# A change to a kernel

A Trainium2 kernel in raw Bass. Each change is traced through the code before it is run; then its result is given, and at the end why.

## The inputs

The reference program's inputs, by name, type and shape:

~~~text
x: float32 [4, 256, 128]
ctx_1024: float32 [4, 256, 128]
L0_attn_Wq: float32 [128, 128]
L0_attn_Wk: float32 [128, 128]
L0_attn_Wv: float32 [128, 128]
L0_attn_Wo: float32 [128, 128]
L0_xattn_W_kv: float32 [128, 256]
L0_xattn_W_q: float32 [128, 128]
L0_xattn_W_proj: float32 [128, 128]
L0_xattn_b_proj: float32 [128]
L0_ffn_gate_w: float32 [128, 8]
L0_ffn_w1: float32 [8, 128, 512]
L0_ffn_b1: float32 [8, 512]
L0_ffn_w2: float32 [8, 512, 128]
L0_ffn_b2: float32 [8, 128]
~~~

## The kernel

This version passes the check below. Parts that the changes do not touch are left out, as marked.

~~~python
from contextlib import ExitStack
import concourse.bass as bass
from concourse import mybir
ALU = mybir.AluOpType
ACT = mybir.ActivationFunctionType
AX_X = mybir.AxisListType.X
F32 = mybir.dt.float32
BF16 = mybir.dt.bfloat16
U32 = mybir.dt.uint32
NB, S, D = 4, 256, 128
P = 128
NT = S // P
NH, HD = 16, 8
NG, GH = 4, 4
NE, TOPK, FF = 8, 2, 512
NC = FF // P
NPART = 3
BLOCK = NPART * HD
ROWS = NPART * BLOCK
NFILL = NPART * NPART
MAXROW = ROWS
VW = 32
VC = HD + 1
SCALE = float(HD) ** -0.5
EPS = 1e-5
NHID = 4
UP_EARLY = 8
WARM = 16
MASKED = -2.0 ** 100
FFN_STEPS = ((-11, "u0"), (-10, "u1"), (-9, "u2"), (-8, "u3"), (-4, "u4"), (-3, "u5"), (-2, "u6"), (-1, "u7"),
             (1, "g0 g1"), (2, "d0 g2 d1"), (3, "d2 g3"), (4, "g4 g5 d3 d4"), (5, "s0 g6 g7 d5"), (6, "u8 d6"),
             (8, "d7 u9 d8"), (9, "s1 u10 d9 u11 d10 d11 s2"),
             (10, "u12 u13 d12 u14 d13 u15 d14 d15 s3"))
LAG = 11
NJOB = 2 * NB
GRP_UNITS = (3, 4)
def plan():
    extra = {}
    def put(half, *step):
        extra.setdefault(half, []).append(step)
    start = [("ln_stats", 0, 0), ("ln_apply", 0, 0), ("ln_turn", 0, 0), ("ln_stats", 0, 1), ("ln_apply", 0, 1),
             ("ln_stats", 0, 2), ("ln_stats", 0, 3), ("constants", 0, 0), ("qk_self", 0, 0), ("ln_turn", 0, 1),
             ("qk_cast", 0, 0), ("qk_self", 0, 1), ("ln_apply", 0, 2), ("ln_apply", 0, 3), ("stack_fill", 0, 0),
             ("stack_fill", 0, 1), ("keep_warm", 0, 0)]
    put(0, "ln_turn", 0, 2)
    put(1, "ln_turn", 0, 3)
    put(1, "qk_self", 0, 2)
    put(2, "ctx_turn", 1, 0)
    put(2, "v_self", 0, 0)
    put(3, "k_cross", 1, 0)
    put(3, "ctx_turn", 1, 1)
    put(4, "k_cross", 1, 1)
    put(4, "v_cross", 1, 0)
    put(5, "qk_self", 0, 3)
    put(5, "v_cross", 1, 1)
    put(6, "ctx_turn", 1, 2)
    put(7, "k_cross", 1, 2)
    put(7, "ctx_turn", 1, 3)
    put(8, "k_cross", 1, 3)
    put(9, "v_cross", 1, 2)
    put(10, "v_cross", 1, 3)
    for b, half in ((2, 7), (3, 12)):
        put(half, "stack_write", 0, b)
        put(half + 1, "stack_read", 0, b)
    for b in range(NB):
        put(16 + 3 * b, "k_split", 1, b)
        put(17 + 3 * b, "stack_write_k", 1, b)
    for b in range(1, NB):
        put(8 * b + 1, "v_self", 0, b)
    for j in range(NJOB):
        s, b = divmod(j, NB)
        n = 2 * NG * j
        put(n + 2 * NG, "max_rows", s, b)
        m = n + LAG + 10
        put(m, "o_turn", s, b)
        put(m + 1, "o_back", s, b)
        put(m + 2, "o_proj", s, b)
        put(m + 2, "ln_stats", s + 1, b)
        put(m + 3, "ln_apply", s + 1, b)
# ... lines 80 to 88 left out
    last = 2 * NG * NJOB + LAG
    for half, names in FFN_STEPS:
# ... lines 91 to 98 left out
    order = list(start)
    for half in range(last + 24):
        units = []
        for kind, m in (("scores_max", half), ("scores_exp", half - LAG)):
# ... lines 103 to 105 left out
                units += [(u - 2 * h, (kind, s, b, n % NG, u)) for u in range(2 * h, min(2 * h + 2, GRP_UNITS[s]))]
        order += [step for _, step in sorted(units, key=lambda unit: unit[0])]
        n, h = divmod(half - LAG - 2, 2)
        if 0 <= n < NJOB * NG:
            order.append(("values", *divmod(n // NG, NB), n % NG, h))
        order += extra.get(half, [])
    uses = {"ln_turn": 1, "qk_self": 1, "v_self": 1, "ctx_turn": 1, "k_cross": 1, "v_cross": 1, "q_cross": 1,
            "max_rows": 1, "o_turn": 2, "o_back": 1, "o_proj": 1, "route": 1}
    count, total, steps = [0, 0], 0, []
    a_unit = b_unit = 0
    norms = {}
    for kind, s, b, *g in order:
        misc = []
        first_qk = kind == "qk_self" and b < 2
        for _ in range(0 if first_qk else uses.get(kind, 0)):
            bank = total % 2
            count[bank] += 1
            misc.append((bank, count[bank]))
            total += 1
        st = dict(kind=kind, s=s, b=b, g=g[0] if g else 0, u=g[1] if len(g) > 1 else 0, misc=misc, unit=0,
                  norm=norms.get(kind, 0))
# ... lines 127 to 135 left out
def a_units_until(job):
    return sum(NG * GRP_UNITS[j // NB] for j in range(job + 1))
def b_units_until(group):
    return sum(GRP_UNITS[n // (NG * NB)] for n in range(group + 1))
def build(nc, x, ctx_in, w_self, w_cross, b_proj, rope, gate_w, w1_biases, w2, out):
    steps, a_total, b_total = plan()
    use = {(st["kind"], st["s"], st["b"]): st["misc"] for st in steps if st["misc"]}
    scratch = nc.dram_tensor("scratch", [2, NB, 2, NPART, P, S], BF16).ap()
    with ExitStack() as ctx:
        def sb(name, shape, dt=F32):
            return ctx.enter_context(nc.sbuf_tensor(name, shape, dt))
        def sem(name):
            return ctx.enter_context(nc.semaphore(name))
        def sems(name, n=NB):
            return [sem(f"{name}{i}") for i in range(n)]
        res = sb("res", [P, NB, NT, D])
        ctx_tok = sb("ctx_tok", [P, NB, NT, D])
        wQK = sb("wQK", [P, 2, D])
# ... lines 154 to 159 left out
        ident16 = sb("ident16", [P, P], BF16)
        mask16 = sb("mask16", [P, GH, P], BF16)
        mask16T = sb("mask16T", [P, GH, P], BF16)
        ones = sb("ones", [P, P])
        neg_half = sb("neg_half", [P, NT])
        euler = sb("euler", [P, NE])
# ... lines 166 to 169 left out
        xnT = sb("xnT", [P, NB, S])
        ctxT = sb("ctxT", [P, NB, S])
        rot = sb("rot", [P, 2, 2, 2, S])
        kc = sb("kc", [P, NB, S])
        hid = sb("hid", [P, NHID, NC, S])
        parts = hid[:, 0:3].rearrange("p n c t -> p (n c t)").bitcast(BF16).rearrange(
            "p (b w i t) -> p b w i t", b=NB, w=2, i=NPART)
        parts_ctx = sb("parts_ctx", [P, NB, NPART, S], BF16)
        stackQ = sb("stackQ", [MAXROW + 2, NB, NH, S], BF16)
        stackK = sb("stackK", [MAXROW + 2, NB, NH, S], BF16)
        ones16 = sb("ones16", [P, S], BF16)
        V = sb("V", [P, 2, NB, NT, NH, VC])
        negmax = sb("negmax", [P, NB, NH, NT])
        maxT = sb("maxT", [NT * NH, NB, 2, P], BF16)
        E = sb("E", [P, 3, GH, NT, S])
# ... lines 185 to 192 left out
        NW = 6
        w1s = sb("w1s", [P, NW, FF + NC])
        w2s = sb("w2s", [P, NW, NC, D])
        psA = ctx.enter_context(nc.psum_tensor("psA", [P, 2, 512], F32))
        psB = ctx.enter_context(nc.psum_tensor("psB", [P, 2, 512], F32))
        psV = ctx.enter_context(nc.psum_tensor("psV", [P, 2, 512], F32))
        psM = ctx.enter_context(nc.psum_tensor("psM", [P, 2, 512], F32))
        def up_bank(q):
            if q < UP_EARLY:
                return psA[:, q % 2]
            return (psA[:, 0], psA[:, 1], psB[:, 0], psB[:, 1])[(q - UP_EARLY) % 4]
        def sum_bank(b):
            return psV[:, b % 2]
        x_in, ctx_loaded = sems("x_in"), sem("ctx_loaded")
        wQK_in, wVO_in, wC_in, rope_in = sem("wQK_in"), sem("wVO_in"), sem("wC_in"), sem("rope_in")
        gate_in, bproj_in = sem("gate_in"), sem("bproj_in")
        ident_set, consts, v_init, v_zeroed = sem("ident_set"), sem("consts"), sem("v_init"), sem("v_zeroed")
        ones16_set, ones_in = sem("ones16_set"), sem("ones_in")
        misc_full, misc_taken = sems("misc_full", 2), sems("misc_taken", 2)
        var_ready, rstd_ready, xn_ready = sem("var_ready"), sem("rstd_ready"), sem("xn_ready")
        parts_k_self, parts_q_self = sems("parts_k_self"), sems("parts_q_self")
        scr_k_self, scr_q_self = sems("scr_k_self"), sems("scr_q_self")
        parts_k, parts_q, scr_k = sems("parts_k"), sems("parts_q"), sems("scr_k")
        rope_first, qk_full = sem("rope_first"), sem("qk_full")
        first_sum, first_rest = sem("first_sum"), sem("first_rest")
        q_in, k_in, maxrow_in = sems("q_in"), sems("k_in"), sems("maxrow_in")
        a_full, a_taken = sem("a_full"), sem("a_taken")
        b_full, b_taken = sem("b_full"), sem("b_taken")
# ... lines 221 to 224 left out
        b2_in, bias2_added = sems("b2_in"), sem("bias2_added")
        w1_in, w2_in, w2_scaled = sems("w1_in", NW), sems("w2_in", NW), sem("w2_scaled")
        up_full, gelu_done, down_done = sem("up_full"), sem("gelu_done"), sem("down_done")
        up_taken, y_taken = sem("up_taken"), sem("y_taken")
        stored = sem("stored")
        dve_own, pool_own = sem("dve_own"), sem("pool_own")
        block = ctx.enter_context(nc.Block())
        @block.sync
        def _(sp):
            for b in range(NB):
                sp.dma_start(res[:, b], x[b].rearrange("(t p) d -> p t d", p=P)).then_inc(x_in[b], 16)
                if b == 0:
                    sp.dma_start(wQK[:, :, :], w_self[:, 0:2, :]).then_inc(wQK_in, 16)
                    sp.dma_start(rope_sb[:, :, :], rope).then_inc(rope_in, 16)
            sp.dma_start(ctx_tok[:, :, :, :],
                         ctx_in.rearrange("b (t p) d -> p (b t) d", p=P)).then_inc(ctx_loaded, 16)
            sp.dma_start(wVO[:, :, :], w_self[:, 4:6, :]).then_inc(wVO_in, 16)
            sp.dma_start(wC[:, :, :], w_cross).then_inc(wC_in, 16)
            sp.dma_start(gate_sb[:, :], gate_w).then_inc(gate_in, 16)
            sp.dma_start(bproj[:, :], b_proj.partition_broadcast(P)).then_inc(bproj_in, 16)
            def write_parts(s, b, which, src, done):
                sp.dma_start(scratch[s, b, which].rearrange("i p t -> p i t"), src).then_inc(done, 16)
            def read_q(s, b):
                src = scratch[s, b, 0]
                thrice = bass.AP(src.tensor, src.offset, [[NH * S, NPART * HD], [0, NPART], [1, NH * S]])
                sp.dma_start(stackQ[0:ROWS, b], thrice).then_inc(q_in[b], 16)
            def fill_k(b, i, r, ready):
                sp.wait_ge(ready, r + 1)
                sp.dma_start(stackK[i * BLOCK + r:(i + 1) * BLOCK:NPART, b], parts[:, b, 1, r]).then_inc(k_in[b], 16)
            def fill_q(b, i, r, ready):
                sp.wait_ge(ready, i + 1)
                sp.dma_start(stackQ[i * BLOCK + r:(i + 1) * BLOCK:NPART, b], parts[:, b, 0, i]).then_inc(q_in[b], 16)
            def read_k(s, b):
                src = scratch[s, b, 1]
                by_part = bass.AP(src.tensor, src.offset, [[NH * S, HD], [P * S, NPART], [1, NH * S]])
                for i in range(NPART):
                    r = i * NPART * HD
                    sp.dma_start(stackK[r:r + NPART * HD, b], by_part).then_inc(k_in[b], 16)
            sp.wait_ge(ones16_set, 1)
            for i in range(2):
                half = ones16[i * P // 2:(i + 1) * P // 2, :]
                sp.dma_start(stackK[MAXROW + i:MAXROW + i + 1].rearrange("o b h t -> o (b h) t"),
                             half).then_inc(ones_in, 16)
            for st in steps:
                kind, s, b = st["kind"], st["s"], st["b"]
                if kind == "stack_fill" and s == 0:
                    for r in range(NPART):
                        for i in range(NPART):
                            fill_k(b, i, r, parts_k_self[b])
                if kind == "stack_fill" and (s == 1 or b > 0):
                    for i in range(NPART):
                        for r in range(NPART):
                            fill_q(b, i, r, parts_q[b] if s == 1 else parts_q_self[b])
                if kind == "stack_write" and s == 0:
                    sp.wait_ge(parts_k_self[b], NPART)
                    write_parts(0, b, 1, parts[:, b, 1], scr_k_self[b])
                    sp.wait_ge(parts_q_self[b], NPART)
                    write_parts(0, b, 0, parts[:, b, 0], scr_q_self[b])
                if kind == "stack_read" and s == 0:
                    sp.wait_ge(scr_k_self[b], 16)
                    read_k(s, b)
                    sp.wait_ge(scr_q_self[b], 16)
                    read_q(s, b)
                if kind == "stack_write_k":
                    sp.wait_ge(parts_k[b], NPART)
                    write_parts(s, b, 1, parts_ctx[:, b], scr_k[b])
                if kind == "stack_read_k":
                    sp.wait_ge(b_full, b_units_until(NG * (b + 1) - 1))
                    sp.wait_ge(scr_k[b], 16)
                    read_k(s, b)
                if kind == "max_rows":
                    sp.wait_ge(misc_taken[st["misc"][0][0]], st["misc"][0][1])
                    for i in range(2):
                        sp.dma_start(stackQ[MAXROW + i:MAXROW + i + 1, b].rearrange("o h (t q) -> o (h t) q", t=NT),
# ... lines 299 to 322 left out
        def _(pool):
            own = [0]
            def then(ins):
                own[0] += 1
                ins.then_inc(pool_own, 1)
                pool.wait_ge(pool_own, own[0])
            def split(src, dst, ready):
                pool.tensor_copy(dst[:, 0], src).then_inc(ready, 1)
                pool.wait_ge(ready, 1)
                then(pool.tensor_tensor(src, src, dst[:, 0], ALU.subtract))
                pool.tensor_copy(dst[:, 1], src).then_inc(ready, 1)
                pool.wait_ge(ready, 2)
                pool.tensor_tensor(dst[:, 2], src, dst[:, 1], ALU.subtract).then_inc(ready, 1)
            def constants():
                pool.memset(euler[:, :], 2.718281828459045).then_inc(consts, 1)
                then(pool.memset(ident16[:, :], 0.0))
                pool.affine_select(out=ident16[:, :], in_=ident16[:, :], compare_op=ALU.not_equal, fill=1.0, base=0,
                                   pattern=[[-1, P]], channel_multiplier=1).then_inc(consts, 1)
                for m, sign in ((mask16, 1), (mask16T, -1)):
                    then(pool.memset(m[:, :, :], 0.0))
                    pool.affine_select(out=m[:, :, :], in_=m[:, :, :], compare_op=ALU.is_ge, fill=MASKED, base=0,
                                       pattern=[[0, GH], [-sign, P]], channel_multiplier=sign).then_inc(consts, 1)
            then(pool.memset(neg_half[:, :], -0.5))
            then(pool.memset(ident[:, :], 0.0))
            pool.affine_select(out=ident[:, :], in_=ident[:, :], compare_op=ALU.not_equal, fill=1.0, base=0,
                               pattern=[[-1, P]], channel_multiplier=1).then_inc(ident_set, 1)
            pool.memset(ones16[:, :], 1.0).then_inc(ones16_set, 1)
            pool.memset(V[:, :, :, :, :, HD:VC].rearrange("p w b t h o -> p (w b t) (h o)"), 1.0).then_inc(v_init, 1)
            pool.memset(ones[:, :], 1.0).then_inc(consts, 1)
            def rsqrt_var(n, b):
                pool.wait_ge(var_ready, n + 1)
                then(pool.tensor_scalar(rstd[:, b, :], mv[:, b, :, 1], EPS, None, ALU.add))
                pool.tensor_tensor(rstd[:, b, :], rstd[:, b, :], neg_half[:, :], ALU.pow).then_inc(rstd_ready, 1)
                pool.wait_ge(rstd_ready, n + 1)
            for st in steps:
                kind, s, b, g, misc = st["kind"], st["s"], st["b"], st["g"], st["misc"]
                if kind == "ln_stats":
                    rsqrt_var(st["norm"], b)
                if kind == "constants":
                    constants()
                if kind == "qk_self" and b >= 2:
                    for bank, k in misc:
                        pool.wait_ge(misc_taken[bank], k)
                    for w, ready in ((1, parts_k_self[b]), (0, parts_q_self[b])):
                        cs, sn = rot[:, b % 2, 0, w], rot[:, b % 2, 1, w]
                        then(pool.tensor_tensor(cs, cs, sn, ALU.add))
                        split(cs, parts[:, b, w], ready)
                if kind == "q_cross":
                    if b == 0:
# ... lines 372 to 376 left out
                if kind == "k_split":
                    for bank, k in use[("k_cross", s, b)]:
                        pool.wait_ge(misc_taken[bank], k)
                    split(kc[:, b], parts_ctx[:, b], parts_k[b])
                if kind == "route":
                    bank, k = misc[0]
                    pool.wait_ge(misc_taken[bank], k)
                    pool.tensor_tensor(small[:, b, 1, 0:1], euler[:, 0:1], small[:, b, 0, 0:1],
                                       ALU.pow).then_inc(probs_ready, 1)
# ... lines 386 to 394 left out
        def _(dve):
            own = [0]
            def then(ins):
                own[0] += 1
                ins.then_inc(dve_own, 1)
                dve.wait_ge(dve_own, own[0])
            def split(src, dst, ready):
                dve.tensor_copy(dst[:, 0], src).then_inc(ready, 1)
                dve.wait_ge(ready, 1)
                then(dve.tensor_tensor(src, src, dst[:, 0], ALU.subtract))
                dve.tensor_copy(dst[:, 1], src).then_inc(ready, 1)
                dve.wait_ge(ready, 2)
                dve.tensor_tensor(dst[:, 2], src, dst[:, 1], ALU.subtract).then_inc(ready, 1)
            def rope_terms(bank, out, sem_done):
                h = P // 2
                raw = bank.rearrange("p (w t) -> p w t", w=2)
                cos = rope_sb[:, 0:1, :].to_broadcast([P, 2, S])
                dve.tensor_tensor(out[:, 0], raw, cos, ALU.mult)
                dve.tensor_tensor(out[0:h, 1], raw[h:P], rope_sb[0:h, 1:2, :].to_broadcast([h, 2, S]), ALU.mult)
                dve.tensor_tensor(out[h:P, 1], raw[0:h], rope_sb[h:P, 1:2, :].to_broadcast([h, 2, S]),
                                  ALU.mult).then_inc(sem_done, 1)
            dve.memset(psV[:, :, :], 0.0).then_inc(v_zeroed, 1)
            for st in steps:
# ... lines 418 to 429 left out
                if kind == "ln_apply":
                    dve.wait_ge(rstd_ready, st["norm"] + 1)
                    for t in range(NT):
                        last = dve.tensor_scalar(xn[:, b, t, :], res[:, b, t, :], mv[:, b, t, 0:1], rstd[:, b, t:t + 1],
                                                 ALU.subtract, ALU.mult)
                    last.then_inc(xn_ready, 1)
                if kind == "qk_self":
                    if b < 2:
                        if b == 0:
                            dve.wait_ge(rope_in, 16)
                        dve.wait_ge(qk_full, b + 1)
                        rope_terms(psB[:, b], rot[:, b], rope_first)
                        dve.wait_ge(rope_first, b + 1)
                        if b == 0:
                            both = ((1, parts_k_self[b]), (0, parts_q_self[b]))
                            for w, ready in both:
                                dve.tensor_tensor(rot[:, b, 0, w], rot[:, b, 0, w], rot[:, b, 1, w],
                                                  ALU.add).then_inc(first_sum, 1)
# ... lines 448 to 456 left out
                                                  ALU.subtract).then_inc(ready, 1)
                            continue
                        for w, ready in ((1, parts_k_self[b]), (0, parts_q_self[b])):
                            cs = rot[:, b, 0, w]
                            then(dve.tensor_tensor(cs, cs, rot[:, b, 1, w], ALU.add))
                            split(cs, parts[:, b, w], ready)
                    else:
                        bank, k = misc[0]
                        dve.wait_ge(misc_full[bank], k)
                        dve.wait_ge(parts_q_self[b - 2], NPART)
                        rope_terms(psM[:, bank], rot[:, b % 2], misc_taken[bank])
                if kind == "q_cross":
                    bank, k = misc[0]
                    dve.wait_ge(misc_full[bank], k)
                    qq, dst = rot[:, b % 2, 0, 0], parts[:, b, 0]
                    dve.tensor_copy(dst[:, 0], psM[:, bank, 0:S]).then_inc(parts_q[b], 1)
                    dve.wait_ge(parts_q[b], 1)
                    dve.tensor_tensor(qq, psM[:, bank, 0:S], dst[:, 0], ALU.subtract).then_inc(misc_taken[bank], 1)
                    dve.wait_ge(misc_taken[bank], k)
                    dve.tensor_copy(dst[:, 1], qq).then_inc(parts_q[b], 1)
                    dve.wait_ge(parts_q[b], 2)
                    dve.tensor_tensor(dst[:, 2], qq, dst[:, 1], ALU.subtract).then_inc(parts_q[b], 1)
                if kind == "scores_max":
                    u, bank = st["u"], unit % 2
                    dve.wait_ge(a_full, unit + 1)
                    if s == 0 and u == 0:
                        h, nh, t = g * GH, GH, 0
# ... lines 484 to 518 left out
                if kind == "route":
# ... lines 520 to 522 left out
                    then(dve.max(v[:, 4], psM[:, bank, 0:NE]))
                    dve.max_index(top_i[:, b, :], v[:, 4], psM[:, bank, 0:NE]).then_inc(chosen, 1)
                    dve.tensor_tensor(v[:, 0, 0:1], v[:, 4, 1:2], v[:, 4, 0:1], ALU.subtract).then_inc(misc_taken[bank], 1)
                if kind == "route_pick":
                    v = small[:, b]
# ... lines 528 to 536 left out
                                      ALU.mult).then_inc(w2_scaled, 1)
                if kind == "moe_up" and 2 * (b * TOPK + s) + g < UP_EARLY:
                    n = b * TOPK + s
                    q = 2 * n + g
                    if q == 0:
                        for i in range(NB):
                            dve.wait_ge(q_in[i], (16 * NFILL if i < 2 else 16) + 16 * NFILL)
                    dve.wait_ge(up_full, q + 1)
                    dve.tensor_copy(hid[:, n % NHID, 2 * g:2 * g + 2, :],
                                    up_bank(q).rearrange("p (c t) -> p c t", c=2)).then_inc(up_taken, 1)
                if kind == "moe_out":
                    dve.wait_ge(down_done, 2 * TOPK * (b + 1))
                    dve.wait_ge(bias2_added, b + 1)
# ... lines 550 to 552 left out
        def _(act):
            for st in steps:
                kind, s, b, g, misc, unit = st["kind"], st["s"], st["b"], st["g"], st["misc"], st["unit"]
                job = s * NB + b
                if kind == "ln_turn":
                    bank, k = misc[0]
                    act.wait_ge(misc_full[bank], k)
                    if s < 2:
                        act.activation(xnT[:, b, :], psM[:, bank, 0:S], ACT.Copy).then_inc(misc_taken[bank], 1)
                    else:
                        act.activation(xnT[:, b, :], psM[:, bank, 0:S], ACT.Copy,
                                       accum_out=seqsum[:, b, 0:1]).then_inc(misc_taken[bank], 1)
                if kind == "qk_cast":
                    for n, done in enumerate((first_sum, first_rest)):
                        for m, (w, ready) in enumerate(((1, parts_k_self[b]), (0, parts_q_self[b]))):
                            act.wait_ge(done, m + 1)
                            act.activation(parts[:, b, w, n], rot[:, b, 0, w], ACT.Copy).then_inc(ready, 1)
                if kind == "stack_fill" and s == 0 and b == 0:
                    for i in range(NPART):
                        for r in range(NPART):
                            act.wait_ge(parts_q_self[b], i + 1)
                            act.dma_start(stackQ[i * BLOCK + r:(i + 1) * BLOCK:NPART, b],
                                          parts[:, b, 0, i]).then_inc(q_in[b], 16)
                if kind == "ctx_turn":
                    bank, k = misc[0]
                    act.wait_ge(misc_full[bank], k)
                    act.activation(ctxT[:, b, :], psM[:, bank, 0:S], ACT.Copy).then_inc(misc_taken[bank], 1)
                if kind in ("v_self", "v_cross"):
                    bank, k = misc[0]
                    act.wait_ge(misc_full[bank], k)
                    act.activation(V[:, s, b, :, :, 0:HD],
                                   psM[:, bank, 0:S].rearrange("p (t h d) -> p t h d", t=NT, h=NH),
                                   ACT.Copy).then_inc(misc_taken[bank], 1)
                if kind == "k_cross":
                    bank, k = misc[0]
                    act.wait_ge(misc_full[bank], k)
                    act.activation(kc[:, b], psM[:, bank, 0:S], ACT.Copy).then_inc(misc_taken[bank], 1)
                if kind == "scores_exp":
                    grp = job * NG + g
                    u, bank = st["u"], unit % 2
                    if grp >= 3 and u == 0:
                        act.wait_ge(v_full, grp - 2)
                    act.wait_ge(b_full, unit + 1)
                    if s == 0 and u < 2:
# ... lines 597 to 631 left out
        def _(pe):
            def misc_free(bank, k):
                if k > 1:
                    pe.wait_ge(misc_taken[bank], k - 1)
            def taken(kind, s, b):
                for bank, k in use[(kind, s, b)]:
                    pe.wait_ge(misc_taken[bank], k)
            def turn(src, bank):
                for t in range(NT):
                    last = pe.transpose(psM[:, bank, t * P:(t + 1) * P], src[:, t, :], ident[:, :])
                return last
            for st in steps:
# ... lines 644 to 648 left out
                if kind == "ln_turn":
                    if s == 0 and b == 0:
                        pe.wait_ge(ident_set, 1)
                    pe.wait_ge(xn_ready, st["norm"] + 1)
                    turn(xn[:, b], bank).then_inc(misc_full[bank], 1)
                if kind == "qk_self":
                    if b == 0:
                        pe.wait_ge(wQK_in, 16)
                    taken("ln_turn", 0, b)
                    dst, full = (psB[:, b], qk_full) if b < 2 else (psM[:, bank], misc_full[bank])
                    for w in range(2):
                        last = pe.matmul(dst[:, w * S:(w + 1) * S], wQK[:, w, :], xnT[:, b, :], start=True, stop=True)
                    last.then_inc(full, 1)
                if kind == "v_self":
                    if b == 0:
                        pe.wait_ge(wVO_in, 16)
                    for t in range(NT):
                        last = pe.matmul(psM[:, bank, t * P:(t + 1) * P], xnT[:, b, t * P:(t + 1) * P], wVO[:, 0, :],
                                         start=True, stop=True)
                    last.then_inc(misc_full[bank], 1)
                if kind == "ctx_turn":
                    if b == 0:
                        pe.wait_ge(ctx_loaded, 16)
                    turn(ctx_tok[:, b], bank).then_inc(misc_full[bank], 1)
                if kind == "k_cross":
                    if b == 0:
                        pe.wait_ge(wC_in, 16)
                    taken("ctx_turn", 1, b)
                    pe.matmul(psM[:, bank, 0:S], wC[:, 1, :], ctxT[:, b, :], start=True,
                              stop=True).then_inc(misc_full[bank], 1)
                if kind == "v_cross":
                    for t in range(NT):
                        last = pe.matmul(psM[:, bank, t * P:(t + 1) * P], ctxT[:, b, t * P:(t + 1) * P], wC[:, 2, :],
                                         start=True, stop=True)
                    last.then_inc(misc_full[bank], 1)
                if kind == "q_cross":
                    taken("ln_turn", 1, b)
                    pe.matmul(psM[:, bank, 0:S], wC[:, 0, :], xnT[:, b, :], start=True,
                              stop=True).then_inc(misc_full[bank], 1)
                if kind == "keep_warm":
                    pe.wait_ge(consts, 5)
                    pe.wait_ge(parts_q_self[b], NPART)
                    for _ in range(WARM):
                        pe.matmul(psA[:, 0], ident16[:, :], mask16[:, :, :].rearrange("p h k -> p (h k)"), start=True,
                                  stop=True)
                if kind == "scores_max":
                    u, bank = st["u"], unit % 2
                    if g == 0 and u == 0:
                        own_fills = 16 * NFILL if b < 2 else 16
                        pe.wait_ge(q_in[b], own_fills + 16 * NFILL * s)
                        own_fills = 16 * NFILL if b < 2 else 16 * NPART
                        pe.wait_ge(k_in[b], own_fills + 16 * NPART * s)
                    if unit >= 2:
                        pe.wait_ge(a_taken, unit - 1)
                    if s == 0 and u == 0:
                        heads, t, keys = range(g * GH, (g + 1) * GH), 0, P
                    elif s == 0:
                        heads, t, keys = range(g * GH + 2 * (u - 1), g * GH + 2 * u), 1, S
# ... lines 707 to 717 left out
                if kind == "max_rows":
                    pe.wait_ge(a_taken, a_units_until(job))
                    pe.transpose(psM[0:NT * NH, bank, 0:P], negmax[:, b], ident[:, :]).then_inc(misc_full[bank], 1)
                if kind == "scores_exp":
                    u, bank = st["u"], unit % 2
                    if g == 0 and u == 0:
                        pe.wait_ge(maxrow_in[b], 32 * (s + 1))
                    if unit >= 2:
                        pe.wait_ge(b_taken, unit - 1)
                    if s == 0 and u < 2:
                        heads, t, q0 = range(g * GH + 2 * u, g * GH + 2 * u + 2), 0, 0
                    elif s == 0:
                        heads, t, q0 = range(g * GH, (g + 1) * GH), 1, P
                    else:
                        heads, t, q0 = range(g * GH + 2 * (u % 2), g * GH + 2 * (u % 2) + 2), u // 2, 0
                    n = S - q0
                    if unit == 0:
                        pe.wait_ge(ones_in, 32)
                    for i, h in enumerate(heads):
                        last = pe.matmul(psB[:, bank, i * n:(i + 1) * n], stackK[:, b, h, t * P:(t + 1) * P],
                                         stackQ[:, b, h, q0:S], start=(s == 1 or i == 0), stop=(s == 1),
                                         skip_group_check=True)
                    if s == 0:
                        blocks = psB[:, bank].rearrange("p (h q) -> p h q", h=len(heads))[:, :, 0:P]
                        last = pe.matmul(blocks, ident16[:, :], mask16T[:, 0:len(heads), :], start=False, stop=True,
# ... lines 743 to 823 left out
def kernel(x, ctx_1024, L0_attn_Wq, L0_attn_Wk, L0_attn_Wv, L0_attn_Wo, L0_xattn_W_kv, L0_xattn_W_q,
# ... lines 825 to 839 left out
    sign = np.where(np.arange(HD) < HD // 2, -1.0, 1.0).astype(np.float32)[:, None]
    rope = np.stack([np.repeat(np.cos(angle), NH, axis=0), np.repeat(np.sin(angle) * sign, NH, axis=0)], axis=1)
# ... lines 842 to 851 left out
    args = [nc.dram_tensor(k, v.shape, mybir.dt.from_np(v.dtype), kind="ExternalInput").ap() for k, v in arrays.items()]
    out = nc.dram_tensor("out_dram", (NB, S, D), F32, kind="ExternalOutput").ap()
# ... lines 854 to 857 left out
~~~

## The check

Each version is built for the chip and then run in the instruction-level simulator with its race detector on. The run must end, and the outputs must be finite and agree with the reference within bounds. A version can fail by a data race, a semaphore race, a deadlock, NaN or inf, wrong values, a read of memory that it has not written, or a refusal by the build. The simulator fills memory that was never written with NaN and refuses most reads of bytes that still belong to an earlier tile.

## Change 1, to the kernel above

~~~diff
--- before.py
+++ after.py
@@ -25,7 +25,7 @@
 EPS = 1e-5
 NHID = 4
 UP_EARLY = 8
-WARM = 16
+WARM = 10
 MASKED = -2.0 ** 100
 FFN_STEPS = ((-11, "u0"), (-10, "u1"), (-9, "u2"), (-8, "u3"), (-4, "u4"), (-3, "u5"), (-2, "u6"), (-1, "u7"),
              (1, "g0 g1"), (2, "d0 g2 d1"), (3, "d2 g3"), (4, "g4 g5 d3 d4"), (5, "s0 g6 g7 d5"), (6, "u8 d6"),
@@ -38,30 +38,32 @@
     extra = {}
     def put(half, *step):
         extra.setdefault(half, []).append(step)
-    start = [("ln_stats", 0, 0), ("ln_apply", 0, 0), ("ln_turn", 0, 0), ("ln_stats", 0, 1), ("ln_apply", 0, 1),
-             ("ln_stats", 0, 2), ("ln_stats", 0, 3), ("constants", 0, 0), ("qk_self", 0, 0), ("ln_turn", 0, 1),
-             ("qk_cast", 0, 0), ("qk_self", 0, 1), ("ln_apply", 0, 2), ("ln_apply", 0, 3), ("stack_fill", 0, 0),
-             ("stack_fill", 0, 1), ("keep_warm", 0, 0)]
+    start = [("ln_stats", 0, 0), ("constants", 0, 0), ("ln_apply", 0, 0), ("ln_turn", 0, 0), ("ln_stats", 0, 1),
+             ("constants", 0, 1), ("ln_apply", 0, 1), ("ln_stats", 0, 2), ("ln_stats", 0, 3), ("qk_self", 0, 0),
+             ("ln_turn", 0, 1), ("qk_cast", 0, 0), ("qk_self", 0, 1), ("stack_put", 0, 0), ("ctx_turn", 1, 0),
+             ("ctx_turn", 1, 1), ("keep_warm", 0, 0), ("stack_fill", 0, 0), ("stack_get", 0, 0), ("k_cross", 1, 0),
+             ("v_cross", 1, 0), ("keep_warm", 0, 1), ("stack_put", 0, 1), ("stack_fill", 0, 1), ("stack_get", 0, 1),
+             ("ln_apply", 0, 2)]
     put(0, "ln_turn", 0, 2)
-    put(1, "ln_turn", 0, 3)
-    put(1, "qk_self", 0, 2)
-    put(2, "ctx_turn", 1, 0)
-    put(2, "v_self", 0, 0)
-    put(3, "k_cross", 1, 0)
-    put(3, "ctx_turn", 1, 1)
+    put(1, "ln_apply", 0, 3)
+    put(1, "v_self", 0, 0)
+    put(2, "qk_self", 0, 2)
+    put(3, "rope", 0, 2)
+    put(3, "ln_turn", 0, 3)
     put(4, "k_cross", 1, 1)
-    put(4, "v_cross", 1, 0)
     put(5, "qk_self", 0, 3)
-    put(5, "v_cross", 1, 1)
-    put(6, "ctx_turn", 1, 2)
-    put(7, "k_cross", 1, 2)
-    put(7, "ctx_turn", 1, 3)
-    put(8, "k_cross", 1, 3)
-    put(9, "v_cross", 1, 2)
-    put(10, "v_cross", 1, 3)
-    for b, half in ((2, 7), (3, 12)):
-        put(half, "stack_write", 0, b)
-        put(half + 1, "stack_read", 0, b)
+    put(6, "v_cross", 1, 1)
+    put(7, "ctx_turn", 1, 2)
+    put(7, "max_rows", 0, 0)
+    put(8, "rope", 0, 3)
+    put(9, "k_cross", 1, 2)
+    put(9, "ctx_turn", 1, 3)
+    put(10, "v_cross", 1, 2)
+    put(12, "k_cross", 1, 3)
+    put(13, "v_cross", 1, 3)
+    put(9, "stack_write", 0, 2)
+    put(10, "stack_read", 0, 2)
+    put(14, "stack_write", 0, 3)
     for b in range(NB):
         put(16 + 3 * b, "k_split", 1, b)
         put(17 + 3 * b, "stack_write_k", 1, b)
@@ -70,7 +72,10 @@
     for j in range(NJOB):
         s, b = divmod(j, NB)
         n = 2 * NG * j
-        put(n + 2 * NG, "max_rows", s, b)
+        if j > 0:
+            put(n + 2 * NG, "max_rows", s, b)
+        if j == 1:
+            put(n + 2 * NG + 1, "stack_read", 0, 3)
         m = n + LAG + 10
         put(m, "o_turn", s, b)
         put(m + 1, "o_back", s, b)
@@ -109,15 +114,14 @@
         if 0 <= n < NJOB * NG:
             order.append(("values", *divmod(n // NG, NB), n % NG, h))
         order += extra.get(half, [])
-    uses = {"ln_turn": 1, "qk_self": 1, "v_self": 1, "ctx_turn": 1, "k_cross": 1, "v_cross": 1, "q_cross": 1,
+    uses = {"ln_turn": 1, "v_self": 1, "ctx_turn": 1, "k_cross": 1, "v_cross": 1, "q_cross": 1,
             "max_rows": 1, "o_turn": 2, "o_back": 1, "o_proj": 1, "route": 1}
     count, total, steps = [0, 0], 0, []
     a_unit = b_unit = 0
     norms = {}
     for kind, s, b, *g in order:
         misc = []
-        first_qk = kind == "qk_self" and b < 2
-        for _ in range(0 if first_qk else uses.get(kind, 0)):
+        for _ in range(uses.get(kind, 0)):
             bank = total % 2
             count[bank] += 1
             misc.append((bank, count[bank]))
@@ -197,6 +201,10 @@
         psB = ctx.enter_context(nc.psum_tensor("psB", [P, 2, 512], F32))
         psV = ctx.enter_context(nc.psum_tensor("psV", [P, 2, 512], F32))
         psM = ctx.enter_context(nc.psum_tensor("psM", [P, 2, 512], F32))
+        def own_q(b):
+            return 32 if b == 0 else 16
+        def own_k(b):
+            return 16 * NFILL if b < 2 else 16 * NPART
         def up_bank(q):
             if q < UP_EARLY:
                 return psA[:, q % 2]
@@ -211,7 +219,7 @@
         misc_full, misc_taken = sems("misc_full", 2), sems("misc_taken", 2)
         var_ready, rstd_ready, xn_ready = sem("var_ready"), sem("rstd_ready"), sem("xn_ready")
         parts_k_self, parts_q_self = sems("parts_k_self"), sems("parts_q_self")
-        scr_k_self, scr_q_self = sems("scr_k_self"), sems("scr_q_self")
+        scr_k_self, scr_q_self, scr_q_rest = sems("scr_k_self"), sems("scr_q_self"), sem("scr_q_rest")
         parts_k, parts_q, scr_k = sems("parts_k"), sems("parts_q"), sems("scr_k")
         rope_first, qk_full = sem("rope_first"), sem("qk_full")
         first_sum, first_rest = sem("first_sum"), sem("first_rest")
@@ -228,6 +236,9 @@
         up_taken, y_taken = sem("up_taken"), sem("y_taken")
         stored = sem("stored")
         dve_own, pool_own = sem("dve_own"), sem("pool_own")
+        def thrice(s, b, i, n):
+            src = scratch[s, b, 0, i:i + n]
+            return bass.AP(src.tensor, src.offset, [[NH * S, n * HD], [0, NPART], [1, NH * S]])
         block = ctx.enter_context(nc.Block())
         @block.sync
         def _(sp):
@@ -245,9 +256,7 @@
             def write_parts(s, b, which, src, done):
                 sp.dma_start(scratch[s, b, which].rearrange("i p t -> p i t"), src).then_inc(done, 16)
             def read_q(s, b):
-                src = scratch[s, b, 0]
-                thrice = bass.AP(src.tensor, src.offset, [[NH * S, NPART * HD], [0, NPART], [1, NH * S]])
-                sp.dma_start(stackQ[0:ROWS, b], thrice).then_inc(q_in[b], 16)
+                sp.dma_start(stackQ[0:ROWS, b], thrice(s, b, 0, NPART)).then_inc(q_in[b], 16)
             def fill_k(b, i, r, ready):
                 sp.wait_ge(ready, r + 1)
                 sp.dma_start(stackK[i * BLOCK + r:(i + 1) * BLOCK:NPART, b], parts[:, b, 1, r]).then_inc(k_in[b], 16)
@@ -271,10 +280,13 @@
                     for r in range(NPART):
                         for i in range(NPART):
                             fill_k(b, i, r, parts_k_self[b])
-                if kind == "stack_fill" and (s == 1 or b > 0):
+                if kind == "stack_fill" and s == 1:
                     for i in range(NPART):
                         for r in range(NPART):
-                            fill_q(b, i, r, parts_q[b] if s == 1 else parts_q_self[b])
+                            fill_q(b, i, r, parts_q[b])
+                if kind == "stack_get" and b == 1:
+                    sp.wait_ge(scr_q_self[b], 16)
+                    read_q(s, b)
                 if kind == "stack_write" and s == 0:
                     sp.wait_ge(parts_k_self[b], NPART)
                     write_parts(0, b, 1, parts[:, b, 1], scr_k_self[b])
@@ -333,15 +345,9 @@
                 pool.tensor_copy(dst[:, 1], src).then_inc(ready, 1)
                 pool.wait_ge(ready, 2)
                 pool.tensor_tensor(dst[:, 2], src, dst[:, 1], ALU.subtract).then_inc(ready, 1)
-            def constants():
-                pool.memset(euler[:, :], 2.718281828459045).then_inc(consts, 1)
-                then(pool.memset(ident16[:, :], 0.0))
-                pool.affine_select(out=ident16[:, :], in_=ident16[:, :], compare_op=ALU.not_equal, fill=1.0, base=0,
-                                   pattern=[[-1, P]], channel_multiplier=1).then_inc(consts, 1)
-                for m, sign in ((mask16, 1), (mask16T, -1)):
-                    then(pool.memset(m[:, :, :], 0.0))
-                    pool.affine_select(out=m[:, :, :], in_=m[:, :, :], compare_op=ALU.is_ge, fill=MASKED, base=0,
-                                       pattern=[[0, GH], [-sign, P]], channel_multiplier=sign).then_inc(consts, 1)
+            def causal(m, sign):
+                pool.affine_select(out=m[:, :, :], in_=m[:, :, :], compare_op=ALU.is_ge, fill=MASKED, base=0,
+                                   pattern=[[0, GH], [-sign, P]], channel_multiplier=sign).then_inc(consts, 1)
             then(pool.memset(neg_half[:, :], -0.5))
             then(pool.memset(ident[:, :], 0.0))
             pool.affine_select(out=ident[:, :], in_=ident[:, :], compare_op=ALU.not_equal, fill=1.0, base=0,
@@ -349,6 +355,9 @@
             pool.memset(ones16[:, :], 1.0).then_inc(ones16_set, 1)
             pool.memset(V[:, :, :, :, :, HD:VC].rearrange("p w b t h o -> p (w b t) (h o)"), 1.0).then_inc(v_init, 1)
             pool.memset(ones[:, :], 1.0).then_inc(consts, 1)
+            pool.memset(euler[:, :], 2.718281828459045).then_inc(consts, 1)
+            pool.memset(ident16[:, :], 0.0)
+            then(pool.memset(mask16[:, :, :], 0.0))
             def rsqrt_var(n, b):
                 pool.wait_ge(var_ready, n + 1)
                 then(pool.tensor_scalar(rstd[:, b, :], mv[:, b, :, 1], EPS, None, ALU.add))
@@ -358,11 +367,15 @@
                 kind, s, b, g, misc = st["kind"], st["s"], st["b"], st["g"], st["misc"]
                 if kind == "ln_stats":
                     rsqrt_var(st["norm"], b)
-                if kind == "constants":
-                    constants()
-                if kind == "qk_self" and b >= 2:
-                    for bank, k in misc:
-                        pool.wait_ge(misc_taken[bank], k)
+                if kind == "constants" and b == 0:
+                    pool.affine_select(out=ident16[:, :], in_=ident16[:, :], compare_op=ALU.not_equal, fill=1.0, base=0,
+                                       pattern=[[-1, P]], channel_multiplier=1).then_inc(consts, 1)
+                    causal(mask16, 1)
+                if kind == "constants" and b == 1:
+                    then(pool.memset(mask16T[:, :, :], 0.0))
+                    causal(mask16T, -1)
+                if kind == "rope":
+                    pool.wait_ge(rope_first, b + 1)
                     for w, ready in ((1, parts_k_self[b]), (0, parts_q_self[b])):
                         cs, sn = rot[:, b % 2, 0, w], rot[:, b % 2, 1, w]
                         then(pool.tensor_tensor(cs, cs, sn, ALU.add))
@@ -433,12 +446,14 @@
                         last = dve.tensor_scalar(xn[:, b, t, :], res[:, b, t, :], mv[:, b, t, 0:1], rstd[:, b, t:t + 1],
                                                  ALU.subtract, ALU.mult)
                     last.then_inc(xn_ready, 1)
-                if kind == "qk_self":
+                if kind == "rope" or (kind == "qk_self" and b < 2):
+                    if b == 0:
+                        dve.wait_ge(rope_in, 16)
+                    dve.wait_ge(qk_full, b + 1)
+                    if b >= 2:
+                        dve.wait_ge(parts_q_self[b - 2], NPART)
+                    rope_terms(psB[:, b % 2], rot[:, b % 2], rope_first)
                     if b < 2:
-                        if b == 0:
-                            dve.wait_ge(rope_in, 16)
-                        dve.wait_ge(qk_full, b + 1)
-                        rope_terms(psB[:, b], rot[:, b], rope_first)
                         dve.wait_ge(rope_first, b + 1)
                         if b == 0:
                             both = ((1, parts_k_self[b]), (0, parts_q_self[b]))
@@ -460,11 +475,6 @@
                             cs = rot[:, b, 0, w]
                             then(dve.tensor_tensor(cs, cs, rot[:, b, 1, w], ALU.add))
                             split(cs, parts[:, b, w], ready)
-                    else:
-                        bank, k = misc[0]
-                        dve.wait_ge(misc_full[bank], k)
-                        dve.wait_ge(parts_q_self[b - 2], NPART)
-                        rope_terms(psM[:, bank], rot[:, b % 2], misc_taken[bank])
                 if kind == "q_cross":
                     bank, k = misc[0]
                     dve.wait_ge(misc_full[bank], k)
@@ -540,7 +550,7 @@
                     q = 2 * n + g
                     if q == 0:
                         for i in range(NB):
-                            dve.wait_ge(q_in[i], (16 * NFILL if i < 2 else 16) + 16 * NFILL)
+                            dve.wait_ge(q_in[i], own_q(i) + 16 * NFILL)
                     dve.wait_ge(up_full, q + 1)
                     dve.tensor_copy(hid[:, n % NHID, 2 * g:2 * g + 2, :],
                                     up_bank(q).rearrange("p (c t) -> p c t", c=2)).then_inc(up_taken, 1)
@@ -567,12 +577,21 @@
                         for m, (w, ready) in enumerate(((1, parts_k_self[b]), (0, parts_q_self[b]))):
                             act.wait_ge(done, m + 1)
                             act.activation(parts[:, b, w, n], rot[:, b, 0, w], ACT.Copy).then_inc(ready, 1)
-                if kind == "stack_fill" and s == 0 and b == 0:
-                    for i in range(NPART):
-                        for r in range(NPART):
-                            act.wait_ge(parts_q_self[b], i + 1)
-                            act.dma_start(stackQ[i * BLOCK + r:(i + 1) * BLOCK:NPART, b],
-                                          parts[:, b, 0, i]).then_inc(q_in[b], 16)
+                if kind == "stack_put" and b == 0:
+                    act.wait_ge(parts_q_self[b], 2)
+                    act.dma_start(scratch[0, b, 0, 0:2].rearrange("i p t -> p i t"),
+                                  parts[:, b, 0, 0:2]).then_inc(scr_q_self[b], 16)
+                    act.wait_ge(parts_q_self[b], NPART)
+                    act.dma_start(scratch[0, b, 0, 2], parts[:, b, 0, 2]).then_inc(scr_q_rest, 16)
+                if kind == "stack_put" and b == 1:
+                    act.wait_ge(parts_q_self[b], NPART)
+                    act.dma_start(scratch[0, b, 0].rearrange("i p t -> p i t"),
+                                  parts[:, b, 0]).then_inc(scr_q_self[b], 16)
+                if kind == "stack_get" and b == 0:
+                    act.wait_ge(scr_q_self[b], 16)
+                    act.dma_start(stackQ[0:2 * BLOCK, b], thrice(0, b, 0, 2)).then_inc(q_in[b], 16)
+                    act.wait_ge(scr_q_rest, 16)
+                    act.dma_start(stackQ[2 * BLOCK:ROWS, b], thrice(0, b, 2, 1)).then_inc(q_in[b], 16)
                 if kind == "ctx_turn":
                     bank, k = misc[0]
                     act.wait_ge(misc_full[bank], k)
@@ -655,10 +674,12 @@
                     if b == 0:
                         pe.wait_ge(wQK_in, 16)
                     taken("ln_turn", 0, b)
-                    dst, full = (psB[:, b], qk_full) if b < 2 else (psM[:, bank], misc_full[bank])
+                    if b >= 2:
+                        pe.wait_ge(rope_first, b - 1)
                     for w in range(2):
-                        last = pe.matmul(dst[:, w * S:(w + 1) * S], wQK[:, w, :], xnT[:, b, :], start=True, stop=True)
-                    last.then_inc(full, 1)
+                        last = pe.matmul(psB[:, b % 2, w * S:(w + 1) * S], wQK[:, w, :], xnT[:, b, :], start=True,
+                                         stop=True)
+                    last.then_inc(qk_full, 1)
                 if kind == "v_self":
                     if b == 0:
                         pe.wait_ge(wVO_in, 16)
@@ -686,18 +707,15 @@
                     pe.matmul(psM[:, bank, 0:S], wC[:, 0, :], xnT[:, b, :], start=True,
                               stop=True).then_inc(misc_full[bank], 1)
                 if kind == "keep_warm":
-                    pe.wait_ge(consts, 5)
-                    pe.wait_ge(parts_q_self[b], NPART)
+                    pe.wait_ge(consts, 4)
                     for _ in range(WARM):
                         pe.matmul(psA[:, 0], ident16[:, :], mask16[:, :, :].rearrange("p h k -> p (h k)"), start=True,
                                   stop=True)
                 if kind == "scores_max":
                     u, bank = st["u"], unit % 2
                     if g == 0 and u == 0:
-                        own_fills = 16 * NFILL if b < 2 else 16
-                        pe.wait_ge(q_in[b], own_fills + 16 * NFILL * s)
-                        own_fills = 16 * NFILL if b < 2 else 16 * NPART
-                        pe.wait_ge(k_in[b], own_fills + 16 * NPART * s)
+                        pe.wait_ge(q_in[b], own_q(b) + 16 * NFILL * s)
+                        pe.wait_ge(k_in[b], own_k(b) + 16 * NPART * s)
                     if unit >= 2:
                         pe.wait_ge(a_taken, unit - 1)
                     if s == 0 and u == 0:
@@ -733,6 +751,9 @@
                     n = S - q0
                     if unit == 0:
                         pe.wait_ge(ones_in, 32)
+                        pe.wait_ge(consts, 5)
+                    if unit < 2:
+                        pe.wait_ge(rope_first, unit + 3)
                     for i, h in enumerate(heads):
                         last = pe.matmul(psB[:, bank, i * n:(i + 1) * n], stackK[:, b, h, t * P:(t + 1) * P],
                                          stackQ[:, b, h, q0:S], start=(s == 1 or i == 0), stop=(s == 1),
~~~

### Trace

1. Hunks in order.
- `WARM` 16 to 10: matmul count into `psA[:, 0]`.
- `plan()`: new start list with a split `constants`, new kinds `stack_put`, `stack_get` and `rope`, a second `keep_warm`, and moved halves.
- `max_rows 0 0` moves to half 7; `stack_read 0 3` moves to half 17.
- `uses` loses `qk_self`, so it takes no psM bank.
- `own_q`, `own_k`: expected counts on `q_in`, `k_in`.
- New semaphore `scr_q_rest`; `thrice` becomes a shared function.
- SP: query fills for s=0 go; `stack_get` b=1 reads scratch.
- Pool: constants split, `ident16` memset without `then`; `rope` waits on `rope_first`.
- DVE: one rope path, reading `psB[:, b % 2]`; the `moe_up` wait uses `own_q`.
- ACT: `stack_put`, `stack_get` b=0 through DRAM.
- PE: `qk_self` always in psB; `keep_warm` waits 4; `scores_exp` gains two waits.

2. Constants. Pool increments `consts` for ones (1), euler (2), ident16 (3), mask16 (4), mask16T (5). All come from one queue in that order. `keep_warm` reads ident16 and mask16 after `pe.wait_ge(consts, 4)`, which is exactly those. mask16T is first read in `scores_exp` for s=0, and unit 0 has `pe.wait_ge(consts, 5)` ahead of it. The counts agree.

3. `pool.memset(ident16[:, :], 0.0)` has no increment. Could the in-place `affine_select` of ident16 meet it unfinished? The next instruction is `then(pool.memset(mask16...))`, which waits for its completion. The Trainium skill's page on the GPSIMD engine says that each core starts instruction N+1 as soon as it finishes its share of N, and that completion needs all eight cores. So completion of the mask16 memset implies that of ident16. mask16T keeps its own `then`. That closes both.

4. psB with four users. PE b=0 writes bank 0 and b=1 writes bank 1. b=2 writes bank 0 after `pe.wait_ge(rope_first, b - 1)`, value 1, so DVE has finished rope 0's three reads (only the last increments, on the in-order DVE queue). b=3 writes bank 1 after value 2. DVE waits `qk_full` 1, 2, 3, 4 in the same order. `scores_exp` unit 0 writes bank 0 after `rope_first` 3 (b=2 read), and unit 1 writes bank 1 after 4 (b=3 read). The rope steps are at halves 3 and 8, and unit 0 is at half 11, so neither wait depends on a later step of its own chain. No bank conflict is left.

5. rot. Rope b=2 overwrites `rot[:, 0]` after `dve.wait_ge(parts_q_self[b - 2], NPART)`. For b=0 that is the third query part, after the ACT casts and, in queue order, after the key parts on DVE (some of those lines are left out, but untouched). Pool then waits `rope_first` 3, adds and splits; b=3 uses `rot[:, 1]` with value 4. Does `q_cross`, which writes `rot[:, b % 2, 0, 0]`, come after Pool's reads? Pool's last part for b=2 leads to `scr_q_self[2]`, to `q_in[2]`, to PE's scores of job 2 at half 16; for b=3, to PE at half 24. `q_cross` for s=1 follows `o_proj` of the same b, at half 23 or later for b=0 and 31 for b=1. Ordered through PE.

6. Query path for b=0. ACT waits `parts_q_self[0]` 2, writes parts 0 and 1 to `scratch[0, 0, 0, 0:2]` with `scr_q_self[0]`, then waits 3 and writes part 2 with `scr_q_rest`. `stack_get` waits 16 on each before the matching read. Addresses: `thrice(0, b, 0, 2)` steps `NH * S` = 4096 over 16 rows, repeats 3, runs 4096, making 48 rows for `stackQ[0:48]`. `thrice(0, b, 2, 1)` starts at part 2 and gives 8 × 3 = 24 rows for `stackQ[48:72]`. The row is (i·8 + d)·3 + r; the removed fill put part i, dimension d, copy r at i·24 + d·3 + r. The same rows get the same data, and 0 to 71 are all written.

7. b=1: ACT writes three parts, SP waits `scr_q_self[1]` 16 and `read_q` gives 72 rows, one increment of 16. Counts: `own_q(0)` = 32, `own_q(1..3)` = 16. `own_k` is 144 for b<2 (nine fills, still issued at `stack_fill`) and 48 for others (three DMAs in `read_k`). The s=1 query fills stay nine, 144, matching `16 * NFILL * s`. The `moe_up` wait becomes 176 or 160, the true final counts.

8. WAR on `parts`. The removed fills signalled `q_in` directly as they read parts. Now the read of parts ends at `scr_q_self` or `scr_q_rest`. Each `q_in` DMA is issued only after those waits, so `q_in[0]` at 32 implies both reads of parts are done. `q_cross` writes `parts[:, b, 0]` after PE passed that wait. Ordered.

9. psM rotation. Does any reordering break a wait? The printed PE consumers take bank and k from the same list, and ACT and DVE follow step order. `v_self` and `v_cross` have no `taken`, so the matching `qk_self` or `k_cross` must precede: v_self 0 at half 1 after the start; v_self 1, 2, 3 at 9, 17, 25 after start, 2, 5; v_cross 1, 2, 3 at 6, 10, 13 after k_cross 4, 9, 12. All hold. `k_cross` follows `ctx_turn` in each b, and the b=0 steps that hold the weight waits come first. The PE lines handling an empty `misc` are left out; b<2 already had it empty before.

10. `max_rows 0 0` at half 7: PE waits `a_taken` 12. Job 0's twelve units fall in halves 0 to 7, and extras are appended after units, so the DVE steps precede it. `stack_read 0 3` at half 17 follows the write at 14 and precedes PE's need at 24.

11. Cycles at the start. ACT: turn 0, turn 1, cast, put 0 (needs DVE's third part), ctx turns, get 0, k and v cross, put 1. DVE: apply 0, apply 1, rope 0 and 1, apply 2; these need PE's `qk_self` 0 and 1. `qk_self` 1 needs ACT's turn 1, issued before the cast. PE's ctx turns come after both. SP's first blocked wait is `parts_k_self[0]`, from ACT and DVE; `stack_get` b=1 waits on ACT's put 1, which waits only on DVE. Pool waits only on `var_ready` before rope. Nothing loops back.

12. `keep_warm` without the parts wait writes `psA[:, 0]` twice before `scores_max` unit 0 on the same PE queue, with no reader between. `xn_ready`: apply order 0, 1, 2, 3 matches the norm indices, with 3 at half 1 and its turn at half 3.

13. Weighing. No fault was found in the printed lines. The riskiest new access is PE's reuse of psB for `qk_self` b=2 and 3 and then `scores_exp`; `pe.wait_ge(rope_first, b - 1)` and `pe.wait_ge(rope_first, unit + 3)` close it. What remains is the left-out code around `max_rows` and `stack_read_k`. The forecast is a pass.

Verdict before the run: it passes the check (chance of passing: 88 in 100).

### Result

The version passed the check. It also gave the right result on a Trainium2 chip.

## Why change 1 passed

A near version failed with a data race:

~~~text
RaceCondition: Single-core race (core 0)
WRITE(scratch) without proper synchronization with prior op READ(scratch) that updates k_in2 to 48, but this WRITE only waited on k_in2 >= 0. Both are SDMA packets (numbered per (queue, engine) ring, over the whole run, in the order their producers registered them): prior is packets on HWDGE queue of SP (qSPDynamicHW) engines 0,1,2,3,4,5,6,7 (#38 on engine 0); current is packets on HWDGE queue of SP (qSPDynamicHW) engines 0,1,2,3,4,5,6,7,8,9,10,11,12,13,14,15 (#40 on engine 0): the two DMAs spray these bytes over their engines differently (or the simulator does not know which engine moves whic [cut]
[cut]
~~~

From that version to this one:

~~~diff
--- before.py
+++ after.py
@@ -65,7 +65,4 @@
     put(10, "stack_read", 0, 2)
     put(14, "stack_write", 0, 3)
-    for b, half in ((2, 7), (3, 12)):
-        put(half, "stack_write", 0, b)
-        put(half + 1, "stack_read", 0, b)
     for b in range(NB):
         put(16 + 3 * b, "k_split", 1, b)
~~~

The place most easily broken is the reuse of `scratch` by SP's keys and queries of b = 2 and 3. `put(9, "stack_write", 0, 2)` and `put(10, "stack_read", 0, 2)` replace the loop `for b, half in ((2, 7), (3, 12))`; likewise b = 3 is written once, at half 14, and read at half 17. Each read waits `scr_k_self[b]` or `scr_q_self[b]` at 16. s = 1 uses `scratch[1, ...]`, so no slot is written again.

The near version kept the loop beside the new steps: b = 2 was written at half 7, read at 8 and written again at 9. That second write waits on `parts_k_self[2]`, already 3, not on the read. The message fits: prior READ of `scratch` "that updates k_in2 to 48" is the third DMA of `read_k`, and the WRITE "only waited on k_in2 >= 0". The second write of `scratch[0, 2, 1]` is the pair, since nothing else writes those bytes after that read. `by_part` has 8 as its outermost size, against 24 rows, giving engines 0 to 7; the write uses 16.

The deciding rule: sharing a queue does not order a write after an earlier DMA's read when the two DMAs spray the bytes over their engines differently, as here; the Trainium skill's DMA page says to wait on the first DMA's completion semaphore before issuing the dependent one. The earlier kernel had the loop alone, so one write step and one read step per slot.

The trace in hindsight. The forecast was right. Steps 4, 6, 7 and 8 carried it: `rope_first` guards psB, and the query path's rows and counts agree. Step 10 places b = 3's write and read, but no step checked that the old loop was gone or that each `scratch` slot is written once, which the near version broke.

Step 11, "SP's first blocked wait is `parts_k_self[0]`", is false: `sp.wait_ge(ones16_set, 1)` comes first, met by Pool. Step 11, "Pool waits only on `var_ready` before rope", is false: it also waits on its own `pool_own` and `rstd_ready`. Neither makes a cycle. Steps 5 and 12 rest partly on left-out lines of `plan`, and step 9 on left-out PE lines; the pass settles those orders for the simulator.

To carry over. When a change reschedules DMA steps through a DRAM buffer, list every write and read of each slot and check that no old schedule entry remains to write it again without a wait on the earlier read.
